# A change to a kernel

A Trainium2 kernel in Tile for eight cores. Each change is traced through the code before it is run; then its result is given, and at the end why.

## The inputs

From the reference program:

~~~python
kernel_name = 'mk_seq_postln_d1_jaxref_r4_9938ad'
~~~

The reference program's inputs, by name, type and shape, before any split over the cores:

~~~text
L0_attn_x: bfloat16 [8, 1024, 256]
L0_attn_w_qkv: bfloat16 [256, 768]
L0_attn_w_out: bfloat16 [256, 256]
L0_ffn_fc1_A: bfloat16 [64, 256, 64]
L0_ffn_fc1_B: bfloat16 [64, 64, 1024]
L0_ffn_fc2_A: bfloat16 [64, 1024, 64]
L0_ffn_fc2_B: bfloat16 [64, 64, 256]
L0_ffn_fc1_logits: bfloat16 [64]
L0_ffn_fc2_logits: bfloat16 [64]
~~~

## The kernel

This version passes the check below.

~~~python
import numpy as np
import ml_dtypes
import concourse.bass as bass
from concourse import mybir
from concourse.libnrt import PhysicalAddress, get_dma_mask_from_physical, logical_to_physical_core_id
F32 = mybir.dt.float32
BF = mybir.dt.bfloat16
U32 = mybir.dt.uint32
ALU = mybir.AluOpType
ACTF = mybir.ActivationFunctionType
AX = mybir.AxisListType
P = 128
NT = 8
D = 256
H = 16
HD = 16
FF = 1024
NR = 8
ALL = ("core_a", "core_b", "hbm")
def input_shard_spec():
    return {
        "L0_attn_x": (ALL, None, None),
        "L0_ffn_fc1_A": (None, "core_a", None),
        "L0_ffn_fc1_B": (None, None, ("core_b", "hbm")),
        "L0_ffn_fc2_A": (None, ALL, None),
    }
C_COS, C_SIN, C_ID, C_CAUSAL, C_BLK = 0, 128, 256, 384, 512
C_END = 512 + 136
K_IOTA, K_LT, K_RQ, K_I, K_ONE, K_NH = 0, 128, 192, 193, 194, 322
K_END = 323
def _tables():
    scale = float(HD ** (-0.25))
    half = HD // 2
    inv = (1.0 / np.float32(10000.0) ** (np.arange(half, dtype=np.float32) / np.float32(half))).astype(np.float32)
    fr = np.arange(NT * P, dtype=np.float32)[:, None] * inv[None, :]
    cos = np.cos(fr).astype(np.float32) * scale
    sin = np.sin(fr).astype(np.float32) * scale
    bt = np.zeros((P, C_END), np.float32)
    for t in range(NT):
        c, s = cos[t * P:(t + 1) * P], sin[t * P:(t + 1) * P]
        bt[:, C_COS + t * 16:C_COS + t * 16 + 16] = np.concatenate([c, c], 1)
        bt[:, C_SIN + t * 16:C_SIN + t * 16 + 16] = np.concatenate([-s, s], 1)
    bt[:, C_ID:C_ID + P] = np.eye(P)
    j, i = np.meshgrid(np.arange(P), np.arange(P), indexing="ij")
    bt[:, C_CAUSAL:C_CAUSAL + P] = (i >= j)
    for h in range(8):
        bt[h * 16:(h + 1) * 16, C_BLK + h * 17:C_BLK + (h + 1) * 17] = 1.0
    ft = np.zeros((P, K_END), np.float32)
    ft[:, K_IOTA:K_IOTA + P] = (np.arange(P) % 32)[None, :]
    ii = np.arange(P)
    ft[:, K_LT:K_LT + 64] = (np.arange(64)[None, :] < ii[:, None])
    ft[:, K_RQ] = ii // 32
    ft[:, K_I] = ii
    ft[:, K_ONE:K_ONE + P] = 1.0
    ft[:, K_NH] = -0.5
    return bt.astype(ml_dtypes.bfloat16), ft
def send(cc, arm, sem, every, cols, src):
    lg = arm.logical
    r = lg % NR
    phys = [logical_to_physical_core_id(lg - r + k, arm.node_id_4, trn_type="TRN2") for k in range(NR)]
    masks = [get_dma_mask_from_physical(p, phys[0]) for p in phys]
    dst = PhysicalAddress.from_phys(phys[0])
    cc.remote_dma(every[:, r, cols], src, remote_sem=sem, pid=dst.pnc, routing_id=dst.rid, dma_engine_mask=masks[r])
    if r == 0:
        cc.wait_inc(sem, sum(m.bit_count() for m in masks), acquire=[every[:, :, cols]])
def kernel(tc, ins, outs):
    nc = tc.nc
    x_d, wqkv_d, wout_d = ins["L0_attn_x"], ins["L0_attn_w_qkv"], ins["L0_attn_w_out"]
    a1_d, b1_d = ins["L0_ffn_fc1_A"], ins["L0_ffn_fc1_B"]
    a2_d, b2_d = ins["L0_ffn_fc2_A"], ins["L0_ffn_fc2_B"]
    lg = [ins["L0_ffn_fc1_logits"], ins["L0_ffn_fc2_logits"]]
    out = outs[0]
    bt_np, ft_np = _tables()
    bt_d = nc.inline_tensor(bt_np, name="ktab_bf")
    ft_d = nc.inline_tensor(ft_np, name="ktab_f32")
    with (
        tc.sbuf_pool(name="pers", bufs=1) as pp,
        tc.sbuf_pool(name="work", bufs=2) as wp,
        tc.psum_pool(name="ps", bufs=1) as ps,
    ):
        def S(shape, dt=F32, name="s_ps"):
            return ps.tile(shape, dt, name=name, tag="S", bufs=4)
        def T(shape, dt=BF, name="t_ps"):
            return ps.tile(shape, dt, name=name, tag="T", bufs=2)
        def M(shape, dt=F32, name="m_ps"):
            return ps.tile(shape, dt, name=name, tag="M", bufs=2)
        lrow = pp.tile([64, 2, 64], BF, name="lrow")
        lcolb = pp.tile([64, 2], BF, name="lcolb")
        ft = pp.tile([P, K_END], F32, name="ft")
        bt = pp.tile([P, C_END], BF, name="bt")
        x_sb = pp.tile([P, NT, D], BF, name="x_sb")
        wqkv = pp.tile([P, 2, 768], BF, name="wqkv")
        wout = pp.tile([P, 2, D], BF, name="wout")
        xv = x_d[0].rearrange("(t p) d -> p t d", p=P)
        for s in range(2):
            nc.gpsimd.dma_start(out=lrow[:, s, :], in_=lg[s].rearrange("(o k) -> o k", o=1).to_broadcast([64, 64]))
            nc.gpsimd.dma_start(out=lcolb[:, s:s + 1], in_=lg[s].rearrange("(k o) -> k o", o=1))
        nc.scalar.dma_start(out=bt[:], in_=bt_d[:, :])
        nc.sync.dma_start(out=x_sb[:, 0:4], in_=xv[:, 0:4])
        nc.scalar.dma_start(out=wqkv[:], in_=wqkv_d.rearrange("(a p) n -> p a n", p=P))
        nc.scalar.dma_start(out=ft[:], in_=ft_d[:, :])
        nc.sync.dma_start(out=x_sb[:, 4:8], in_=xv[:, 4:8])
        nc.sync.dma_start(out=wout[:], in_=wout_d.rearrange("(a p) n -> p a n", p=P))
        ident = bt[:, C_ID:C_ID + P]
        causal = bt[:, C_CAUSAL:C_CAUSAL + P]
        lcol = pp.tile([64, 2], F32, name="lcol")
        nc.vector.tensor_copy(out=lcol[:], in_=lcolb[:])
        nmax = pp.tile([64, 2], F32, name="nmax")
        nc.vector.tensor_reduce(out=nmax[:], in_=lrow[:], axis=AX.X, op=ALU.max, negate=True)
        gt = pp.tile([64, 2], F32, name="gt")
        eq = pp.tile([64, 2], F32, name="eq")
        rank = pp.tile([64, 2], F32, name="rank")
        ee = pp.tile([64, 2, 2], F32, name="ee")
        esel = pp.tile([64, 2], F32, name="esel")
        junk = pp.tile([64, 64], F32, name="junk")
        perm = pp.tile([64, 2, P], F32, name="perm")
        widx = []
        for s in range(2):
            nc.vector.tensor_scalar(out=junk[:], in0=lrow[:, s, :], scalar1=lcol[:, s:s + 1], scalar2=None,
                                    op0=ALU.is_gt, op1=ALU.add, accum_out=gt[:, s:s + 1])
            nc.vector.scalar_tensor_tensor(out=junk[:], in0=lrow[:, s, :], scalar=lcol[:, s:s + 1],
                                           in1=ft[0:64, K_LT:K_LT + 64], op0=ALU.is_equal, op1=ALU.mult,
                                           accum_out=eq[:, s:s + 1])
            nc.scalar.activation(out=ee[:, s, 1:2], in_=lcol[:, s:s + 1], func=ACTF.Exp, bias=nmax[:, s:s + 1])
            nc.vector.tensor_copy(out=ee[:, s, 0:1], in_=ft[0:64, K_I:K_I + 1])
        nc.vector.tensor_tensor(out=rank[:], in0=gt[:], in1=eq[:], op=ALU.add)
        for s in range(2):
            nc.vector.tensor_scalar(out=perm[:, s, :], in0=ft[0:64, K_IOTA:K_IOTA + P], scalar1=rank[:, s:s + 1],
                                    scalar2=None, op0=ALU.is_equal)
            nc.vector.scalar_tensor_tensor(out=esel[:, s:s + 1], in0=rank[:, s:s + 1], scalar=31.5,
                                           in1=ee[:, s, 1:2], op0=ALU.is_lt, op1=ALU.mult)
        for s in range(2):
            pi = M([P, 2], name="pi")
            nc.tensor.matmul(pi[:], lhsT=perm[:, s, :], rhs=ee[:, s, :], start=True, stop=True)
            psu = M([P, 1], name="psu")
            nc.tensor.matmul(psu[:], lhsT=ft[0:64, K_ONE:K_ONE + P], rhs=esel[:, s:s + 1], start=True, stop=True)
            idxa = pp.tile([32, 1], U32, name=f"idxa{s}")
            idxb = pp.tile([P, 1], U32, name=f"idxb{s}")
            rs = pp.tile([P, 1], F32, name=f"rs{s}")
            w = pp.tile([P, 1], F32, name=f"w{s}")
            nc.vector.tensor_copy(out=idxa[:], in_=pi[0:32, 0:1])
            nc.vector.tensor_scalar(out=idxb[:], in0=pi[:, 0:1], scalar1=4.0, scalar2=ft[:, K_RQ:K_RQ + 1],
                                    op0=ALU.mult, op1=ALU.add)
            nc.vector.reciprocal(out=rs[:], in_=psu[:])
            nc.vector.tensor_tensor(out=w[:], in0=pi[:, 1:2], in1=rs[:], op=ALU.mult)
            widx.append((idxa, idxb, w))
        abig, bbig = [], []
        RUN = 8192 - 48
        for s, (ad, bd) in enumerate(((a1_d, b1_d), (a2_d, b2_d))):
            idxa, idxb, w = widx[s]
            ab = pp.tile([P, 8192], BF, name=f"ab{s}")
            bb = pp.tile([P, 16, 256], BF, name=f"bb{s}")
            nc.gpsimd.indirect_dma_start(
                out=bb[:].rearrange("p a b -> p (a b)"), out_offset=None,
                in_=bd.rearrange("k (q r) f -> (k q) (r f)", q=4),
                in_offset=bass.IndirectOffsetOnAxis(ap=idxb[:, 0:1], axis=0))
            for rq in range(4):
                nc.gpsimd.indirect_dma_start(
                    out=ab[32 * rq:32 * rq + 32, 0:RUN], out_offset=None,
                    in_=ad.rearrange("k d r -> k (d r)"),
                    in_offset=bass.IndirectOffsetOnAxis(ap=idxa[:, 0:1], axis=0),
                    element_offset=rq * 16)
            abig.append(ab)
            bbig.append(bb)
        xT = pp.tile([P, 2, NT, P], BF, name="xT")
        qT = pp.tile([P, 2, 2, NT, P], BF, name="qT")
        kT = pp.tile([P, 2, NT, P], BF, name="kT")
        ktok = pp.tile([P, NT, D], BF, name="ktok")
        vaug = pp.tile([P, NT, H, 17], BF, name="vaug")
        nc.gpsimd.memset(vaug[:], 1.0)
        qx = [pp.tile([P, 2, D], BF, name=f"qx{i}") for i in range(2)]
        for q in qx:
            nc.gpsimd.memset(q[:], 0.0)
        def a1(t):
            xt_ps = T([P, 2, P], name="xt_ps")
            for a in range(2):
                nc.tensor.transpose(xt_ps[:, a, :], x_sb[:, t, a * P:(a + 1) * P], ident)
            nc.vector.tensor_copy(out=xT[:, :, t, :], in_=xt_ps[:])
            qk_ps = S([P, 512], name="qk_ps")
            v_ps = S([P, 256], name="v_ps")
            for a in range(2):
                nc.tensor.matmul(qk_ps[:], lhsT=xT[:, a, t, :], rhs=wqkv[:, a, 0:512], start=(a == 0), stop=(a == 1))
            for a in range(2):
                nc.tensor.matmul(v_ps[:], lhsT=xT[:, a, t, :], rhs=wqkv[:, a, 512:768], start=(a == 0), stop=(a == 1))
            qk = wp.tile([P, 512], BF, name="qk")
            nc.scalar.copy(out=qk[:], in_=qk_ps[:])
            nc.scalar.copy(out=vaug[:, t, :, 0:16], in_=v_ps[:].rearrange("p (h e) -> p h e", h=H))
            ta = wp.tile([P, 512], BF, name="ta")
            tb = wp.tile([P, 512], BF, name="tb")
            cosv = bt[:, C_COS + t * 16:C_COS + t * 16 + 16].unsqueeze(1).to_broadcast([P, 32, 16])
            nc.vector.tensor_tensor(out=ta[:].rearrange("p (h e) -> p h e", e=16),
                                    in0=qk[:].rearrange("p (h e) -> p h e", e=16), in1=cosv, op=ALU.mult)
            qk4 = qk[:].rearrange("p (h u e) -> p h u e", u=2, e=8)
            tb4 = tb[:].rearrange("p (h u e) -> p h u e", u=2, e=8)
            for u in range(2):
                sv = bt[:, C_SIN + t * 16 + u * 8:C_SIN + t * 16 + u * 8 + 8].unsqueeze(1).to_broadcast([P, 32, 8])
                nc.vector.tensor_tensor(out=tb4[:, :, u, :], in0=qk4[:, :, 1 - u, :], in1=sv, op=ALU.mult)
            tt = wp.tile([P, 512], BF, name="tt")
            nc.vector.tensor_tensor(out=tt[:], in0=ta[:], in1=tb[:], op=ALU.add)
            te = wp.tile([P, 512], BF, name="te")
            nc.scalar.activation(out=te[:], in_=tt[:], func=ACTF.Exp)
            t1 = wp.tile([P, 512], BF, name="t1")
            nc.vector.tensor_scalar(out=t1[:], in0=tt[:], scalar1=1.0, scalar2=None, op0=ALU.add)
            tu = wp.tile([P, 512], BF, name="tu")
            nc.vector.tensor_scalar(out=tu[:], in0=te[:], scalar1=1.0, scalar2=None, op0=ALU.min)
            q = qx[t % 2]
            for o in range(2):
                def ev(ap):
                    return ap.rearrange("p (g o e) -> p g o e", o=2, e=16)[:, :, o, :]
                nc.vector.tensor_tensor(out=ev(q[:, o, :]), in0=ev(t1[:, 0:256]), in1=ev(tu[:, 0:256]), op=ALU.max)
            nc.vector.tensor_tensor(out=ktok[:, t, :], in0=t1[:, 256:512], in1=tu[:, 256:512], op=ALU.max)
            tr = T([P, 6, P], name="tr_ps")
            for a in range(2):
                for o in range(2):
                    nc.tensor.transpose(tr[:, a * 2 + o, :], q[:, o, a * P:(a + 1) * P], ident)
                nc.tensor.transpose(tr[:, 4 + a, :], ktok[:, t, a * P:(a + 1) * P], ident)
            nc.vector.tensor_copy(out=qT[:, :, :, t, :].rearrange("p a o k -> p (a o) k"), in_=tr[:, 0:4, :])
            nc.scalar.copy(out=kT[:, :, t, :], in_=tr[:, 4:6, :])
        for t in range(NT):
            a1(t)
        x1 = pp.tile([P, NT, D], BF, name="x1")
        st_ps = M([P, 2, 136], name="st_ps")
        eps_nh = ft[:, K_NH:K_NH + 1]
        def rstd_of(src_ps, tagn):
            st6 = wp.tile([P, 6], F32, name="st6" + tagn)
            mv = wp.tile([P, 2], F32, name="mv" + tagn)
            ve = wp.tile([P, 1], F32, name="ve" + tagn)
            rstd = wp.tile([P, 1], F32, name="rstd" + tagn)
            nc.vector.bn_stats(out=st6[:], in_=src_ps)
            nc.vector.bn_aggr(out=mv[:], in_=st6[:])
            nc.gpsimd.tensor_scalar(out=ve[:], in0=mv[:, 1:2], scalar1=1e-5, scalar2=None, op0=ALU.add)
            nc.gpsimd.tensor_tensor(out=rstd[:], in0=ve[:], in1=eps_nh, op=ALU.pow)
            return mv, rstd
        def a2(t):
            if t > 0:
                st = wp.tile([P, 2, 136], BF, name="st")
                nc.vector.tensor_tensor(out=st[:], in0=st_ps[:],
                                        in1=bt[:, C_BLK:C_BLK + 136].unsqueeze(1).to_broadcast([P, 2, 136]), op=ALU.mult)
            sc = [S([P, 2, 2, P], name="sc") for _ in range(4)]
            for a in range(2):
                for g in range(4):
                    r = slice(32 * g, 32 * g + 32)
                    nc.tensor.matmul(sc[g][:, a, :, :], lhsT=kT[r, a, t, :], rhs=qT[r, a, :, t, :],
                                     start=(a == 0), stop=(a == 1), skip_group_check=True)
            sT = wp.tile([P, 4, 2, 2, P], BF, name="sT")
            for g in range(4):
                if g < 2:
                    nc.vector.tensor_tensor(
                        out=sT[:, g].rearrange("p a o k -> p (a o) k"), in0=sc[g][:].rearrange("p a o k -> p (a o) k"),
                        in1=causal.unsqueeze(1).to_broadcast([P, 4, P]), op=ALU.mult)
                else:
                    sr = wp.tile([P, 4, P], BF, name="sr")
                    nc.scalar.copy(out=sr[:], in_=sc[g][:].rearrange("p a o k -> p (a o) k"))
                    nc.gpsimd.affine_select(out=sT[:, g].rearrange("p a o k -> p (a o) k"), in_=sr[:],
                                            pattern=[[0, 4], [1, P]], compare_op=ALU.is_ge, fill=0.0, base=0,
                                            channel_multiplier=-1)
            o_ps = M([P, H, 17], name="o_ps")
            first = True
            if t > 0:
                for a in range(2):
                    for o in range(2):
                        nc.tensor.matmul(o_ps[:, a * 8:(a + 1) * 8, :], lhsT=qT[:, a, o, t, :], rhs=st[:, a, :],
                                         start=first, stop=False, skip_group_check=True)
                        first = False
            for g in range(4):
                for a in range(2):
                    for o in range(2):
                        h = a * 8 + 2 * g + o
                        last = (g == 3 and a == 1 and o == 1)
                        nc.tensor.matmul(o_ps[:, h, :], lhsT=sT[:, g, a, o, :], rhs=vaug[:, t, h, :],
                                         start=first, stop=last, skip_group_check=True)
                        first = False
            if t < NT - 1:
                for a in range(2):
                    nc.tensor.matmul(st_ps[:, a, :], lhsT=ktok[:, t, a * P:(a + 1) * P],
                                     rhs=vaug[:, t, a * 8:(a + 1) * 8, :],
                                     start=(t == 0 and a == 0), stop=True, skip_group_check=True)
            den = wp.tile([P, H], F32, name="den")
            rec = wp.tile([P, H], F32, name="rec")
            nc.vector.tensor_scalar(out=den[:], in0=o_ps[:, :, 16], scalar1=1e-6, scalar2=None, op0=ALU.max)
            nc.vector.reciprocal(out=rec[:], in_=den[:])
            ob = wp.tile([P, D], BF, name="ob")
            nc.vector.tensor_tensor(out=ob[:].rearrange("p (h e) -> p h e", e=16), in0=o_ps[:, :, 0:16],
                                    in1=rec[:].unsqueeze(2).to_broadcast([P, H, 16]), op=ALU.mult)
            ot_ps = T([P, 2, P], name="ot_ps")
            for a in range(2):
                nc.tensor.transpose(ot_ps[:, a, :], ob[:, a * P:(a + 1) * P], ident)
            oT = wp.tile([P, 2, P], BF, name="oT")
            nc.scalar.copy(out=oT[:], in_=ot_ps[:])
            y_ps = T([P, D], F32, name="y_ps")
            for a in range(2):
                nc.tensor.matmul(y_ps[:], lhsT=oT[:, a, :], rhs=wout[:, a, :], start=(a == 0), stop=False,
                                 skip_group_check=True)
            for a in range(2):
                nc.tensor.matmul(y_ps[:, a * P:(a + 1) * P], lhsT=xT[:, a, t, :], rhs=ident, start=False,
                                 stop=(a == 1), skip_group_check=True)
            mv, rstd = rstd_of(y_ps[:], "a")
            nc.vector.tensor_scalar(out=x1[:, t, :], in0=y_ps[:], scalar1=mv[:, 0:1], scalar2=rstd[:],
                                    op0=ALU.subtract, op1=ALU.mult)
        for t in range(NT):
            a2(t)
        wmine = pp.tile([P, 512], BF, name="wmine")
        wall = pp.tile([P, NR, 512], BF, name="wall")
        for s in range(2):
            w = widx[s][2]
            bbs = pp.tile([P, 16, 256], BF, name=f"bbs{s}")
            nc.vector.tensor_scalar(out=bbs[:], in0=bbig[s][:], scalar1=w[:], scalar2=None, op0=ALU.mult)
            w_ps = M([P, 256], name="w_ps")
            av = abig[s][:].rearrange("p (d r) -> p d r", r=64)
            for r in range(16):
                nc.tensor.matmul(w_ps[:], lhsT=av[:, :, r], rhs=bbs[:, r, :], start=(r == 0), stop=(r == 15))
            nc.scalar.copy(out=wmine[:, s * 256:(s + 1) * 256], in_=w_ps[:])
        with tc.collective(replica_groups=[list(range(NR))], shared_outs=[wall[:]], sems=1) as cc:
            (recv,) = cc.sems
            inc = cc.remote_dma_broadcast_einops(wall[:], wmine[:], remote_sem=recv, repeat="R p f -> S p R f")
            cc.wait_inc(recv, inc, acquire=[wall[:]])
        mine = pp.tile([P, NT, D], BF, name="mine")
        def ffn(t):
            x1t_ps = T([P, 2, P], name="x1t_ps")
            for a in range(2):
                nc.tensor.transpose(x1t_ps[:, a, :], x1[:, t, a * P:(a + 1) * P], ident)
            x1T = wp.tile([P, 2, P], BF, name="x1T")
            nc.vector.tensor_copy(out=x1T[:], in_=x1t_ps[:])
            hT = wp.tile([P, 8, P], BF, name="hT")
            for hf in range(2):
                h_ps = S([P, 4, P], name="h_ps")
                for j in range(4):
                    ft_i = hf * 4 + j
                    for a in range(2):
                        c0 = (ft_i % 2) * P
                        nc.tensor.matmul(h_ps[:, j, :], lhsT=wall[:, a * 4 + ft_i // 2, c0:c0 + P], rhs=x1T[:, a, :],
                                         start=(j == 0 and a == 0), stop=(a == 1), skip_group_check=True)
                nc.scalar.activation(out=hT[:, hf * 4:(hf + 1) * 4, :], in_=h_ps[:], func=ACTF.Gelu_apprx_tanh)
            y_ps = M([P, D], name="y2_ps")
            for f in range(8):
                nc.tensor.matmul(y_ps[:], lhsT=hT[:, f, :], rhs=wall[:, f, 256:512], start=(f == 0), stop=False,
                                 skip_group_check=True)
            for a in range(2):
                nc.tensor.matmul(y_ps[:, a * P:(a + 1) * P], lhsT=x1T[:, a, :], rhs=ident, start=False, stop=(a == 1),
                                 skip_group_check=True)
            mv, rstd = rstd_of(y_ps[:], "f")
            nc.vector.tensor_scalar(out=mine[:, t, :], in0=y_ps[:], scalar1=mv[:, 0:1], scalar2=rstd[:],
                                    op0=ALU.subtract, op1=ALU.mult)
        every = pp.tile([P, NR, NT * D], BF, name="every")
        nc.gpsimd.memset(every[:], 0.0)
        NP = 4
        TP = NT // NP
        with tc.collective(replica_groups=[list(range(NR))], shared_outs=[every[:]], sems=NP) as cc:
            for pc in range(NP):
                for t in range(pc * TP, (pc + 1) * TP):
                    ffn(t)
                cols = slice(pc * TP * D, (pc + 1) * TP * D)
                for arm in tc.SwitchCoreId([mybir.EngineType.Pool], n=256):
                    send(cc, arm, cc.sems[pc], every, cols, mine[:, pc * TP:(pc + 1) * TP, :].rearrange("p t d -> p (t d)"))
                for tt in range(TP):
                    t = pc * TP + tt
                    eng = nc.sync if tt % 2 == 0 else nc.scalar
                    eng.dma_start(out=out[:, t * P:(t + 1) * P, :].rearrange("r p d -> p r d"),
                                  in_=every[:, :, t * D:(t + 1) * D])
~~~

## The check

Each version is built for the chip and then run in the instruction-level simulator with its race detector on. The run must end, and the outputs must be finite and agree with the reference within bounds. A version can fail by a data race, a semaphore race, a deadlock, NaN or inf, wrong values, a read of memory that it has not written, or a refusal by the build. The simulator fills memory that was never written with NaN and refuses most reads of bytes that still belong to an earlier tile. Tile gives a tile its slot at its first write; tiles of one tag take their slots in the order in which the code first writes them, while other ready work may be reordered; a deadlock over slots is found when the kernel is built.

## Change 1, to the kernel above

~~~diff
--- before.py
+++ after.py
@@ -1,3 +1,4 @@
+import contextlib
 import numpy as np
 import ml_dtypes
 import concourse.bass as bass
@@ -73,17 +74,21 @@
     bt_np, ft_np = _tables()
     bt_d = nc.inline_tensor(bt_np, name="ktab_bf")
     ft_d = nc.inline_tensor(ft_np, name="ktab_f32")
+    ENG = mybir.EngineType
+    CH = [list(range(NR))]
     with (
         tc.sbuf_pool(name="pers", bufs=1) as pp,
-        tc.sbuf_pool(name="work", bufs=2) as wp,
+        tc.sbuf_pool(name="work", bufs=3) as wp,
         tc.psum_pool(name="ps", bufs=1) as ps,
+        contextlib.ExitStack() as es,
     ):
+        es.enter_context(tc.manual_schedule(engines={ENG.PE, ENG.Activation, ENG.DVE, ENG.Pool}))
         def S(shape, dt=F32, name="s_ps"):
             return ps.tile(shape, dt, name=name, tag="S", bufs=4)
-        def T(shape, dt=BF, name="t_ps"):
-            return ps.tile(shape, dt, name=name, tag="T", bufs=2)
-        def M(shape, dt=F32, name="m_ps"):
-            return ps.tile(shape, dt, name=name, tag="M", bufs=2)
+        def Y(shape, dt=F32, name="y_ps"):
+            return ps.tile(shape, dt, name=name, tag="Y", bufs=2)
+        def O(shape, dt=F32, name="o_ps"):
+            return ps.tile(shape, dt, name=name, tag="O", bufs=1)
         lrow = pp.tile([64, 2, 64], BF, name="lrow")
         lcolb = pp.tile([64, 2], BF, name="lcolb")
         ft = pp.tile([P, K_END], F32, name="ft")
@@ -92,99 +97,119 @@
         wqkv = pp.tile([P, 2, 768], BF, name="wqkv")
         wout = pp.tile([P, 2, D], BF, name="wout")
         xv = x_d[0].rearrange("(t p) d -> p t d", p=P)
+        nc.scalar.dma_start(out=bt[:], in_=bt_d[:, :])
+        nc.sync.dma_start(out=x_sb[:, 0:2], in_=xv[:, 0:2])
+        nc.scalar.dma_start(out=wqkv[:], in_=wqkv_d.rearrange("(a p) n -> p a n", p=P))
         for s in range(2):
-            nc.gpsimd.dma_start(out=lrow[:, s, :], in_=lg[s].rearrange("(o k) -> o k", o=1).to_broadcast([64, 64]))
-            nc.gpsimd.dma_start(out=lcolb[:, s:s + 1], in_=lg[s].rearrange("(k o) -> k o", o=1))
-        nc.scalar.dma_start(out=bt[:], in_=bt_d[:, :])
-        nc.sync.dma_start(out=x_sb[:, 0:4], in_=xv[:, 0:4])
-        nc.scalar.dma_start(out=wqkv[:], in_=wqkv_d.rearrange("(a p) n -> p a n", p=P))
+            nc.sync.dma_start(out=lrow[:, s, :], in_=lg[s].rearrange("(o k) -> o k", o=1).to_broadcast([64, 64]))
+            nc.sync.dma_start(out=lcolb[:, s:s + 1], in_=lg[s].rearrange("(k o) -> k o", o=1))
         nc.scalar.dma_start(out=ft[:], in_=ft_d[:, :])
-        nc.sync.dma_start(out=x_sb[:, 4:8], in_=xv[:, 4:8])
+        nc.sync.dma_start(out=x_sb[:, 2:8], in_=xv[:, 2:8])
         nc.sync.dma_start(out=wout[:], in_=wout_d.rearrange("(a p) n -> p a n", p=P))
         ident = bt[:, C_ID:C_ID + P]
         causal = bt[:, C_CAUSAL:C_CAUSAL + P]
+        every = pp.tile([P, NR, NT * D], BF, name="every")
+        vaug = pp.tile([P, NT, H, 17], BF, name="vaug")
+        qx = [pp.tile([P, 2, D], BF, name=f"qx{i}") for i in range(3)]
+        nc.gpsimd.memset(vaug[:, :, :, 16:17], 1.0)
+        for q in qx:
+            nc.gpsimd.memset(q[:], 0.0)
+        nc.vector.memset(every[:, 0:3], 0.0)
+        nc.gpsimd.memset(every[:, 3:4], 0.0)
+        xT = pp.tile([P, 2, NT, P], BF, name="xT")
+        qT = pp.tile([P, 2, 2, NT, P], BF, name="qT")
+        kT = pp.tile([P, 2, NT, P], BF, name="kT")
+        ktok = pp.tile([P, NT, D], BF, name="ktok")
+        def xtr(t0, n):
+            for t in range(t0, t0 + n):
+                xt_ps = Y([P, 2, P], BF, name="xt_ps")
+                for a in range(2):
+                    nc.tensor.transpose(xt_ps[:, a, :], x_sb[:, t, a * P:(a + 1) * P], ident)
+                if t % 2 == 0:
+                    nc.vector.tensor_copy(out=xT[:, :, t, :], in_=xt_ps[:])
+                else:
+                    nc.scalar.copy(out=xT[:, :, t, :], in_=xt_ps[:])
         lcol = pp.tile([64, 2], F32, name="lcol")
-        nc.vector.tensor_copy(out=lcol[:], in_=lcolb[:])
         nmax = pp.tile([64, 2], F32, name="nmax")
-        nc.vector.tensor_reduce(out=nmax[:], in_=lrow[:], axis=AX.X, op=ALU.max, negate=True)
         gt = pp.tile([64, 2], F32, name="gt")
         eq = pp.tile([64, 2], F32, name="eq")
         rank = pp.tile([64, 2], F32, name="rank")
         ee = pp.tile([64, 2, 2], F32, name="ee")
         esel = pp.tile([64, 2], F32, name="esel")
-        junk = pp.tile([64, 64], F32, name="junk")
+        junk = pp.tile([64, 4, 64], F32, name="junk")
         perm = pp.tile([64, 2, P], F32, name="perm")
         widx = []
-        for s in range(2):
-            nc.vector.tensor_scalar(out=junk[:], in0=lrow[:, s, :], scalar1=lcol[:, s:s + 1], scalar2=None,
-                                    op0=ALU.is_gt, op1=ALU.add, accum_out=gt[:, s:s + 1])
-            nc.vector.scalar_tensor_tensor(out=junk[:], in0=lrow[:, s, :], scalar=lcol[:, s:s + 1],
-                                           in1=ft[0:64, K_LT:K_LT + 64], op0=ALU.is_equal, op1=ALU.mult,
-                                           accum_out=eq[:, s:s + 1])
-            nc.scalar.activation(out=ee[:, s, 1:2], in_=lcol[:, s:s + 1], func=ACTF.Exp, bias=nmax[:, s:s + 1])
-            nc.vector.tensor_copy(out=ee[:, s, 0:1], in_=ft[0:64, K_I:K_I + 1])
-        nc.vector.tensor_tensor(out=rank[:], in0=gt[:], in1=eq[:], op=ALU.add)
-        for s in range(2):
-            nc.vector.tensor_scalar(out=perm[:, s, :], in0=ft[0:64, K_IOTA:K_IOTA + P], scalar1=rank[:, s:s + 1],
-                                    scalar2=None, op0=ALU.is_equal)
-            nc.vector.scalar_tensor_tensor(out=esel[:, s:s + 1], in0=rank[:, s:s + 1], scalar=31.5,
-                                           in1=ee[:, s, 1:2], op0=ALU.is_lt, op1=ALU.mult)
-        for s in range(2):
-            pi = M([P, 2], name="pi")
-            nc.tensor.matmul(pi[:], lhsT=perm[:, s, :], rhs=ee[:, s, :], start=True, stop=True)
-            psu = M([P, 1], name="psu")
-            nc.tensor.matmul(psu[:], lhsT=ft[0:64, K_ONE:K_ONE + P], rhs=esel[:, s:s + 1], start=True, stop=True)
-            idxa = pp.tile([32, 1], U32, name=f"idxa{s}")
-            idxb = pp.tile([P, 1], U32, name=f"idxb{s}")
-            rs = pp.tile([P, 1], F32, name=f"rs{s}")
-            w = pp.tile([P, 1], F32, name=f"w{s}")
-            nc.vector.tensor_copy(out=idxa[:], in_=pi[0:32, 0:1])
-            nc.vector.tensor_scalar(out=idxb[:], in0=pi[:, 0:1], scalar1=4.0, scalar2=ft[:, K_RQ:K_RQ + 1],
-                                    op0=ALU.mult, op1=ALU.add)
-            nc.vector.reciprocal(out=rs[:], in_=psu[:])
-            nc.vector.tensor_tensor(out=w[:], in0=pi[:, 1:2], in1=rs[:], op=ALU.mult)
-            widx.append((idxa, idxb, w))
+        def topk_a():
+            nc.vector.tensor_copy(out=lcol[:], in_=lcolb[:])
+            nc.vector.tensor_reduce(out=nmax[:], in_=lrow[:], axis=AX.X, op=ALU.max, negate=True)
+            for s in range(2):
+                nc.scalar.activation(out=ee[:, s, 1:2], in_=lcol[:, s:s + 1], func=ACTF.Exp, bias=nmax[:, s:s + 1])
+                nc.vector.tensor_copy(out=ee[:, s, 0:1], in_=ft[0:64, K_I:K_I + 1])
+                nc.vector.tensor_scalar(out=junk[:, s], in0=lrow[:, s, :], scalar1=lcol[:, s:s + 1], scalar2=None,
+                                        op0=ALU.is_gt, op1=ALU.add, accum_out=gt[:, s:s + 1])
+                nc.vector.scalar_tensor_tensor(out=junk[:, 2 + s], in0=lrow[:, s, :], scalar=lcol[:, s:s + 1],
+                                               in1=ft[0:64, K_LT:K_LT + 64], op0=ALU.is_equal, op1=ALU.mult,
+                                               accum_out=eq[:, s:s + 1])
+            nc.vector.tensor_tensor(out=rank[:], in0=gt[:], in1=eq[:], op=ALU.add)
+            for s in range(2):
+                nc.vector.tensor_scalar(out=perm[:, s, :], in0=ft[0:64, K_IOTA:K_IOTA + P], scalar1=rank[:, s:s + 1],
+                                        scalar2=None, op0=ALU.is_equal)
+                nc.vector.scalar_tensor_tensor(out=esel[:, s:s + 1], in0=rank[:, s:s + 1], scalar=31.5,
+                                               in1=ee[:, s, 1:2], op0=ALU.is_lt, op1=ALU.mult)
+        def topk_b():
+            pi = O([P, 2, 4], name="pi")
+            for s in range(2):
+                nc.tensor.matmul(pi[:, s, 0:2], lhsT=perm[:, s, :], rhs=ee[:, s, :], start=True, stop=True)
+            for s in range(2):
+                nc.tensor.matmul(pi[:, s, 2:3], lhsT=ft[0:64, K_ONE:K_ONE + P], rhs=esel[:, s:s + 1], start=True,
+                                 stop=True)
+            for s in range(2):
+                idxa = pp.tile([32, 1], U32, name=f"idxa{s}")
+                idxb = pp.tile([P, 1], U32, name=f"idxb{s}")
+                rs = pp.tile([P, 1], F32, name=f"rs{s}")
+                w = pp.tile([P, 1], F32, name=f"w{s}")
+                nc.vector.tensor_copy(out=idxa[:], in_=pi[0:32, s, 0:1])
+                nc.vector.tensor_scalar(out=idxb[:], in0=pi[:, s, 0:1], scalar1=4.0, scalar2=ft[:, K_RQ:K_RQ + 1],
+                                        op0=ALU.mult, op1=ALU.add)
+                nc.vector.reciprocal(out=rs[:], in_=pi[:, s, 2:3])
+                nc.vector.tensor_tensor(out=w[:], in0=pi[:, s, 1:2], in1=rs[:], op=ALU.mult)
+                widx.append((idxa, idxb, w))
         abig, bbig = [], []
         RUN = 8192 - 48
-        for s, (ad, bd) in enumerate(((a1_d, b1_d), (a2_d, b2_d))):
-            idxa, idxb, w = widx[s]
-            ab = pp.tile([P, 8192], BF, name=f"ab{s}")
-            bb = pp.tile([P, 16, 256], BF, name=f"bb{s}")
-            nc.gpsimd.indirect_dma_start(
-                out=bb[:].rearrange("p a b -> p (a b)"), out_offset=None,
-                in_=bd.rearrange("k (q r) f -> (k q) (r f)", q=4),
-                in_offset=bass.IndirectOffsetOnAxis(ap=idxb[:, 0:1], axis=0))
-            for rq in range(4):
+        def gathers():
+            for s, (ad, bd) in enumerate(((a1_d, b1_d), (a2_d, b2_d))):
+                idxa, idxb, w = widx[s]
+                ab = pp.tile([P, 8192], BF, name=f"ab{s}")
+                bb = pp.tile([P, 16, 256], BF, name=f"bb{s}")
+                for rq in range(4):
+                    nc.gpsimd.indirect_dma_start(
+                        out=ab[32 * rq:32 * rq + 32, 0:RUN], out_offset=None,
+                        in_=ad.rearrange("k d r -> k (d r)"),
+                        in_offset=bass.IndirectOffsetOnAxis(ap=idxa[:, 0:1], axis=0),
+                        element_offset=rq * 16)
                 nc.gpsimd.indirect_dma_start(
-                    out=ab[32 * rq:32 * rq + 32, 0:RUN], out_offset=None,
-                    in_=ad.rearrange("k d r -> k (d r)"),
-                    in_offset=bass.IndirectOffsetOnAxis(ap=idxa[:, 0:1], axis=0),
-                    element_offset=rq * 16)
-            abig.append(ab)
-            bbig.append(bb)
-        xT = pp.tile([P, 2, NT, P], BF, name="xT")
-        qT = pp.tile([P, 2, 2, NT, P], BF, name="qT")
-        kT = pp.tile([P, 2, NT, P], BF, name="kT")
-        ktok = pp.tile([P, NT, D], BF, name="ktok")
-        vaug = pp.tile([P, NT, H, 17], BF, name="vaug")
-        nc.gpsimd.memset(vaug[:], 1.0)
-        qx = [pp.tile([P, 2, D], BF, name=f"qx{i}") for i in range(2)]
-        for q in qx:
-            nc.gpsimd.memset(q[:], 0.0)
-        def a1(t):
-            xt_ps = T([P, 2, P], name="xt_ps")
-            for a in range(2):
-                nc.tensor.transpose(xt_ps[:, a, :], x_sb[:, t, a * P:(a + 1) * P], ident)
-            nc.vector.tensor_copy(out=xT[:, :, t, :], in_=xt_ps[:])
+                    out=bb[:].rearrange("p a b -> p (a b)"), out_offset=None,
+                    in_=bd.rearrange("k (q r) f -> (k q) (r f)", q=4),
+                    in_offset=bass.IndirectOffsetOnAxis(ap=idxb[:, 0:1], axis=0))
+                abig.append(ab)
+                bbig.append(bb)
+        tmp = {}
+        def qkv(t):
             qk_ps = S([P, 512], name="qk_ps")
-            v_ps = S([P, 256], name="v_ps")
+            v_ps = Y([P, 256], name="v_ps")
             for a in range(2):
                 nc.tensor.matmul(qk_ps[:], lhsT=xT[:, a, t, :], rhs=wqkv[:, a, 0:512], start=(a == 0), stop=(a == 1))
             for a in range(2):
                 nc.tensor.matmul(v_ps[:], lhsT=xT[:, a, t, :], rhs=wqkv[:, a, 512:768], start=(a == 0), stop=(a == 1))
+            tmp["qkv", t] = (qk_ps, v_ps)
+        def evac(t):
+            qk_ps, v_ps = tmp.pop(("qkv", t))
             qk = wp.tile([P, 512], BF, name="qk")
             nc.scalar.copy(out=qk[:], in_=qk_ps[:])
             nc.scalar.copy(out=vaug[:, t, :, 0:16], in_=v_ps[:].rearrange("p (h e) -> p h e", h=H))
+            tmp["qk", t] = qk
+        def rope(t, pool_add):
+            qk = tmp.pop(("qk", t))
             ta = wp.tile([P, 512], BF, name="ta")
             tb = wp.tile([P, 512], BF, name="tb")
             cosv = bt[:, C_COS + t * 16:C_COS + t * 16 + 16].unsqueeze(1).to_broadcast([P, 32, 16])
@@ -196,54 +221,84 @@
                 sv = bt[:, C_SIN + t * 16 + u * 8:C_SIN + t * 16 + u * 8 + 8].unsqueeze(1).to_broadcast([P, 32, 8])
                 nc.vector.tensor_tensor(out=tb4[:, :, u, :], in0=qk4[:, :, 1 - u, :], in1=sv, op=ALU.mult)
             tt = wp.tile([P, 512], BF, name="tt")
-            nc.vector.tensor_tensor(out=tt[:], in0=ta[:], in1=tb[:], op=ALU.add)
+            (nc.gpsimd if pool_add else nc.vector).tensor_tensor(out=tt[:], in0=ta[:], in1=tb[:], op=ALU.add)
+            tmp["tt", t] = tt
+        def expo(t):
+            tt = tmp["tt", t]
             te = wp.tile([P, 512], BF, name="te")
             nc.scalar.activation(out=te[:], in_=tt[:], func=ACTF.Exp)
+            tmp["te", t] = te
+        def elu(t):
+            tt, te = tmp.pop(("tt", t)), tmp.pop(("te", t))
             t1 = wp.tile([P, 512], BF, name="t1")
             nc.vector.tensor_scalar(out=t1[:], in0=tt[:], scalar1=1.0, scalar2=None, op0=ALU.add)
             tu = wp.tile([P, 512], BF, name="tu")
             nc.vector.tensor_scalar(out=tu[:], in0=te[:], scalar1=1.0, scalar2=None, op0=ALU.min)
-            q = qx[t % 2]
+            q = qx[t % 3]
             for o in range(2):
                 def ev(ap):
                     return ap.rearrange("p (g o e) -> p g o e", o=2, e=16)[:, :, o, :]
                 nc.vector.tensor_tensor(out=ev(q[:, o, :]), in0=ev(t1[:, 0:256]), in1=ev(tu[:, 0:256]), op=ALU.max)
             nc.vector.tensor_tensor(out=ktok[:, t, :], in0=t1[:, 256:512], in1=tu[:, 256:512], op=ALU.max)
-            tr = T([P, 6, P], name="tr_ps")
+        def qktr(t):
+            q = qx[t % 3]
+            tr = S([P, 6, P], BF, name="tr_ps")
             for a in range(2):
                 for o in range(2):
                     nc.tensor.transpose(tr[:, a * 2 + o, :], q[:, o, a * P:(a + 1) * P], ident)
                 nc.tensor.transpose(tr[:, 4 + a, :], ktok[:, t, a * P:(a + 1) * P], ident)
+            tmp["tr", t] = tr
+        def trevac(t):
+            tr = tmp.pop(("tr", t))
             nc.vector.tensor_copy(out=qT[:, :, :, t, :].rearrange("p a o k -> p (a o) k"), in_=tr[:, 0:4, :])
             nc.scalar.copy(out=kT[:, :, t, :], in_=tr[:, 4:6, :])
-        for t in range(NT):
-            a1(t)
+        def ok(t):
+            return 0 <= t < NT
+        def a1_period(t):
+            if ok(t + 1):
+                qkv(t + 1)
+            if ok(t):
+                rope(t, t >= 4)
+                expo(t)
+            if ok(t - 1):
+                elu(t - 1)
+                qktr(t - 1)
+            if ok(t - 2):
+                trevac(t - 2)
+            if ok(t + 1):
+                evac(t + 1)
         x1 = pp.tile([P, NT, D], BF, name="x1")
-        st_ps = M([P, 2, 136], name="st_ps")
         eps_nh = ft[:, K_NH:K_NH + 1]
-        def rstd_of(src_ps, tagn):
-            st6 = wp.tile([P, 6], F32, name="st6" + tagn)
-            mv = wp.tile([P, 2], F32, name="mv" + tagn)
-            ve = wp.tile([P, 1], F32, name="ve" + tagn)
-            rstd = wp.tile([P, 1], F32, name="rstd" + tagn)
+        def ln_stats(key, src_ps):
+            st6 = wp.tile([P, 6], F32, name="st6")
+            mv = wp.tile([P, 2], F32, name="mv")
             nc.vector.bn_stats(out=st6[:], in_=src_ps)
             nc.vector.bn_aggr(out=mv[:], in_=st6[:])
+            tmp[key] = mv
+        def ln_rstd(key, neg):
+            mv = tmp[key]
+            ve = wp.tile([P, 1], F32, name="ve")
+            rstd = wp.tile([P, 1], F32, name="rstd")
             nc.gpsimd.tensor_scalar(out=ve[:], in0=mv[:, 1:2], scalar1=1e-5, scalar2=None, op0=ALU.add)
             nc.gpsimd.tensor_tensor(out=rstd[:], in0=ve[:], in1=eps_nh, op=ALU.pow)
-            return mv, rstd
-        def a2(t):
-            if t > 0:
-                st = wp.tile([P, 2, 136], BF, name="st")
-                nc.vector.tensor_tensor(out=st[:], in0=st_ps[:],
-                                        in1=bt[:, C_BLK:C_BLK + 136].unsqueeze(1).to_broadcast([P, 2, 136]), op=ALU.mult)
+            nmr = None
+            if neg:
+                nmr = wp.tile([P, 1], F32, name="nmr")
+                nc.vector.scalar_tensor_tensor(out=nmr[:], in0=mv[:, 0:1], scalar=-1.0, in1=rstd[:], op0=ALU.mult,
+                                               op1=ALU.mult)
+            tmp[key] = (mv, rstd, nmr)
+        def scores(t):
             sc = [S([P, 2, 2, P], name="sc") for _ in range(4)]
             for a in range(2):
                 for g in range(4):
                     r = slice(32 * g, 32 * g + 32)
                     nc.tensor.matmul(sc[g][:, a, :, :], lhsT=kT[r, a, t, :], rhs=qT[r, a, :, t, :],
                                      start=(a == 0), stop=(a == 1), skip_group_check=True)
+            tmp["sc", t] = sc
+        def masks(t):
+            sc = tmp.pop(("sc", t))
             sT = wp.tile([P, 4, 2, 2, P], BF, name="sT")
-            for g in range(4):
+            for g in (2, 0, 3, 1):
                 if g < 2:
                     nc.vector.tensor_tensor(
                         out=sT[:, g].rearrange("p a o k -> p (a o) k"), in0=sc[g][:].rearrange("p a o k -> p (a o) k"),
@@ -254,15 +309,31 @@
                     nc.gpsimd.affine_select(out=sT[:, g].rearrange("p a o k -> p (a o) k"), in_=sr[:],
                                             pattern=[[0, 4], [1, P]], compare_op=ALU.is_ge, fill=0.0, base=0,
                                             channel_multiplier=-1)
-            o_ps = M([P, H, 17], name="o_ps")
+            tmp["sT", t] = sT
+        def state(t):
+            if t == 0:
+                tmp["st_ps"] = ps.tile([P, 2, 136], F32, name="st_ps", tag="ST", bufs=1)
+            for a in range(2):
+                nc.tensor.matmul(tmp["st_ps"][:, a, :], lhsT=ktok[:, t, a * P:(a + 1) * P],
+                                 rhs=vaug[:, t, a * 8:(a + 1) * 8, :],
+                                 start=(t == 0 and a == 0), stop=True, skip_group_check=True)
+        def stmask(t):
+            st = wp.tile([P, 2, 136], BF, name="st")
+            nc.vector.tensor_tensor(out=st[:], in0=tmp["st_ps"][:],
+                                    in1=bt[:, C_BLK:C_BLK + 136].unsqueeze(1).to_broadcast([P, 2, 136]), op=ALU.mult)
+            tmp["st", t] = st
+        def pv(t):
+            o_ps = O([P, H, 17], name="o_ps")
             first = True
             if t > 0:
+                st = tmp.pop(("st", t))
                 for a in range(2):
                     for o in range(2):
                         nc.tensor.matmul(o_ps[:, a * 8:(a + 1) * 8, :], lhsT=qT[:, a, o, t, :], rhs=st[:, a, :],
                                          start=first, stop=False, skip_group_check=True)
                         first = False
-            for g in range(4):
+            sT = tmp.pop(("sT", t))
+            for g in (0, 2, 1, 3):
                 for a in range(2):
                     for o in range(2):
                         h = a * 8 + 2 * g + o
@@ -270,11 +341,9 @@
                         nc.tensor.matmul(o_ps[:, h, :], lhsT=sT[:, g, a, o, :], rhs=vaug[:, t, h, :],
                                          start=first, stop=last, skip_group_check=True)
                         first = False
-            if t < NT - 1:
-                for a in range(2):
-                    nc.tensor.matmul(st_ps[:, a, :], lhsT=ktok[:, t, a * P:(a + 1) * P],
-                                     rhs=vaug[:, t, a * 8:(a + 1) * 8, :],
-                                     start=(t == 0 and a == 0), stop=True, skip_group_check=True)
+            tmp["o", t] = o_ps
+        def onorm(t):
+            o_ps = tmp.pop(("o", t))
             den = wp.tile([P, H], F32, name="den")
             rec = wp.tile([P, H], F32, name="rec")
             nc.vector.tensor_scalar(out=den[:], in0=o_ps[:, :, 16], scalar1=1e-6, scalar2=None, op0=ALU.max)
@@ -282,45 +351,76 @@
             ob = wp.tile([P, D], BF, name="ob")
             nc.vector.tensor_tensor(out=ob[:].rearrange("p (h e) -> p h e", e=16), in0=o_ps[:, :, 0:16],
                                     in1=rec[:].unsqueeze(2).to_broadcast([P, H, 16]), op=ALU.mult)
-            ot_ps = T([P, 2, P], name="ot_ps")
-            for a in range(2):
-                nc.tensor.transpose(ot_ps[:, a, :], ob[:, a * P:(a + 1) * P], ident)
-            oT = wp.tile([P, 2, P], BF, name="oT")
-            nc.scalar.copy(out=oT[:], in_=ot_ps[:])
-            y_ps = T([P, D], F32, name="y_ps")
-            for a in range(2):
-                nc.tensor.matmul(y_ps[:], lhsT=oT[:, a, :], rhs=wout[:, a, :], start=(a == 0), stop=False,
+            tmp["ob", t] = ob
+        def otr(t):
+            ob = tmp.pop(("ob", t))
+            y = Y([P, 512], name="oy_ps")
+            for a in range(2):
+                nc.tensor.matmul(y[:, 256 + a * P:256 + (a + 1) * P], lhsT=ob[:, a * P:(a + 1) * P], rhs=ident,
+                                 start=True, stop=True, skip_group_check=True)
+            oT = wp.tile([P, 256], BF, name="oT")
+            nc.scalar.copy(out=oT[:], in_=y[:, 256:512])
+            tmp["y", t] = (y, oT)
+        def wo(t):
+            y, oT = tmp["y", t]
+            for a in range(2):
+                nc.tensor.matmul(y[:, 0:256], lhsT=oT[:, a * P:(a + 1) * P], rhs=wout[:, a, :], start=(a == 0), stop=False,
                                  skip_group_check=True)
             for a in range(2):
-                nc.tensor.matmul(y_ps[:, a * P:(a + 1) * P], lhsT=xT[:, a, t, :], rhs=ident, start=False,
+                nc.tensor.matmul(y[:, a * P:(a + 1) * P], lhsT=xT[:, a, t, :], rhs=ident, start=False,
                                  stop=(a == 1), skip_group_check=True)
-            mv, rstd = rstd_of(y_ps[:], "a")
-            nc.vector.tensor_scalar(out=x1[:, t, :], in0=y_ps[:], scalar1=mv[:, 0:1], scalar2=rstd[:],
-                                    op0=ALU.subtract, op1=ALU.mult)
-        for t in range(NT):
-            a2(t)
+        def x1norm(t):
+            mv, rstd, nmr = tmp.pop(("mva", t))
+            y, _ = tmp.pop(("y", t))
+            nc.scalar.activation(out=x1[:, t, :], in_=y[:, 0:256], func=ACTF.Identity, bias=nmr[:], scale=rstd[:])
+        def a2_period(t):
+            if ok(t):
+                state(t)
+                masks(t)
+            if ok(t - 1):
+                onorm(t - 1)
+            if ok(t + 1):
+                scores(t + 1)
+                if t >= 0:
+                    stmask(t + 1)
+            if ok(t - 2):
+                ln_stats(("mva", t - 2), tmp["y", t - 2][0][:, 0:256])
+                ln_rstd(("mva", t - 2), True)
+            if ok(t):
+                pv(t)
+            if ok(t - 1):
+                otr(t - 1)
+                wo(t - 1)
+            if ok(t - 2):
+                x1norm(t - 2)
         wmine = pp.tile([P, 512], BF, name="wmine")
         wall = pp.tile([P, NR, 512], BF, name="wall")
-        for s in range(2):
-            w = widx[s][2]
+        def bscale(s):
             bbs = pp.tile([P, 16, 256], BF, name=f"bbs{s}")
-            nc.vector.tensor_scalar(out=bbs[:], in0=bbig[s][:], scalar1=w[:], scalar2=None, op0=ALU.mult)
-            w_ps = M([P, 256], name="w_ps")
+            nc.vector.tensor_scalar(out=bbs[:], in0=bbig[s][:], scalar1=widx[s][2][:], scalar2=None, op0=ALU.mult)
+            tmp["bbs", s] = bbs
+        def compose(s):
+            bbs = tmp.pop(("bbs", s))
+            w_ps = Y([P, 256], name="w_ps")
             av = abig[s][:].rearrange("p (d r) -> p d r", r=64)
             for r in range(16):
                 nc.tensor.matmul(w_ps[:], lhsT=av[:, :, r], rhs=bbs[:, r, :], start=(r == 0), stop=(r == 15))
             nc.scalar.copy(out=wmine[:, s * 256:(s + 1) * 256], in_=w_ps[:])
-        with tc.collective(replica_groups=[list(range(NR))], shared_outs=[wall[:]], sems=1) as cc:
-            (recv,) = cc.sems
-            inc = cc.remote_dma_broadcast_einops(wall[:], wmine[:], remote_sem=recv, repeat="R p f -> S p R f")
-            cc.wait_inc(recv, inc, acquire=[wall[:]])
+        def wgather():
+            with tc.collective(replica_groups=CH, shared_outs=[wall[:]], sems=1) as cc:
+                (recv,) = cc.sems
+                inc = cc.remote_dma_broadcast_einops(wall[:], wmine[:], remote_sem=recv, repeat="R p f -> S p R f")
+                cc.wait_inc(recv, inc, acquire=[wall[:]])
         mine = pp.tile([P, NT, D], BF, name="mine")
-        def ffn(t):
-            x1t_ps = T([P, 2, P], name="x1t_ps")
+        def x1tr(t):
+            x1t_ps = O([P, 2, P], BF, name="x1t_ps")
             for a in range(2):
                 nc.tensor.transpose(x1t_ps[:, a, :], x1[:, t, a * P:(a + 1) * P], ident)
             x1T = wp.tile([P, 2, P], BF, name="x1T")
             nc.vector.tensor_copy(out=x1T[:], in_=x1t_ps[:])
+            tmp["x1T", t] = x1T
+        def ffn1(t):
+            x1T = tmp["x1T", t]
             hT = wp.tile([P, 8, P], BF, name="hT")
             for hf in range(2):
                 h_ps = S([P, 4, P], name="h_ps")
@@ -331,29 +431,71 @@
                         nc.tensor.matmul(h_ps[:, j, :], lhsT=wall[:, a * 4 + ft_i // 2, c0:c0 + P], rhs=x1T[:, a, :],
                                          start=(j == 0 and a == 0), stop=(a == 1), skip_group_check=True)
                 nc.scalar.activation(out=hT[:, hf * 4:(hf + 1) * 4, :], in_=h_ps[:], func=ACTF.Gelu_apprx_tanh)
-            y_ps = M([P, D], name="y2_ps")
+            tmp["hT", t] = hT
+        def ffn2(t):
+            x1T, hT = tmp.pop(("x1T", t)), tmp.pop(("hT", t))
+            y_ps = Y([P, D], name="y2_ps")
             for f in range(8):
                 nc.tensor.matmul(y_ps[:], lhsT=hT[:, f, :], rhs=wall[:, f, 256:512], start=(f == 0), stop=False,
                                  skip_group_check=True)
             for a in range(2):
                 nc.tensor.matmul(y_ps[:, a * P:(a + 1) * P], lhsT=x1T[:, a, :], rhs=ident, start=False, stop=(a == 1),
                                  skip_group_check=True)
-            mv, rstd = rstd_of(y_ps[:], "f")
+            tmp["y2", t] = y_ps
+        def fnorm(t):
+            y_ps = tmp.pop(("y2", t))
+            ln_stats(("mvf", t), y_ps[:])
+            ln_rstd(("mvf", t), False)
+            mv, rstd, _ = tmp.pop(("mvf", t))
             nc.vector.tensor_scalar(out=mine[:, t, :], in0=y_ps[:], scalar1=mv[:, 0:1], scalar2=rstd[:],
                                     op0=ALU.subtract, op1=ALU.mult)
-        every = pp.tile([P, NR, NT * D], BF, name="every")
-        nc.gpsimd.memset(every[:], 0.0)
-        NP = 4
-        TP = NT // NP
-        with tc.collective(replica_groups=[list(range(NR))], shared_outs=[every[:]], sems=NP) as cc:
-            for pc in range(NP):
-                for t in range(pc * TP, (pc + 1) * TP):
-                    ffn(t)
-                cols = slice(pc * TP * D, (pc + 1) * TP * D)
-                for arm in tc.SwitchCoreId([mybir.EngineType.Pool], n=256):
-                    send(cc, arm, cc.sems[pc], every, cols, mine[:, pc * TP:(pc + 1) * TP, :].rearrange("p t d -> p (t d)"))
-                for tt in range(TP):
-                    t = pc * TP + tt
-                    eng = nc.sync if tt % 2 == 0 else nc.scalar
-                    eng.dma_start(out=out[:, t * P:(t + 1) * P, :].rearrange("r p d -> p r d"),
+        PIECES = [(0, 2), (2, 2), (4, 2), (6, 1), (7, 1)]
+        def send_piece(cc, i):
+            t0, n = PIECES[i]
+            cols = slice(t0 * D, (t0 + n) * D)
+            for arm in tc.SwitchCoreId([ENG.Pool], n=256):
+                send(cc, arm, cc.sems[i], every, cols, mine[:, t0:t0 + n, :].rearrange("p t d -> p (t d)"))
+            for t in range(t0, t0 + n):
+                nc.sync.dma_start(out=out[:, t * P:(t + 1) * P, :].rearrange("r p d -> p r d"),
                                   in_=every[:, :, t * D:(t + 1) * D])
+        xtr(0, 2)
+        qkv(0)
+        topk_a()
+        evac(0)
+        xtr(2, 2)
+        topk_b()
+        xtr(4, 4)
+        gathers()
+        for t in range(0, NT + 2):
+            a1_period(t)
+            if t == NT - 1:
+                pass
+        cc2 = None
+        for t in range(-1, NT + 2):
+            a2_period(t)
+            if t == 1:
+                bscale(0)
+                compose(0)
+            if t == 2:
+                bscale(1)
+                compose(1)
+            if t == 3:
+                wgather()
+            if t == 6:
+                cc2 = es.enter_context(tc.collective(replica_groups=CH, shared_outs=[every[:]], sems=len(PIECES)))
+        nxt = 0
+        for t in range(-2, NT + 2):
+            if ok(t + 2):
+                x1tr(t + 2)
+            if ok(t + 1):
+                ffn1(t + 1)
+            if ok(t):
+                ffn2(t)
+            if ok(t - 1):
+                fnorm(t - 1)
+            if nxt < len(PIECES) and sum(PIECES[nxt]) <= t - 1:
+                send_piece(cc2, nxt)
+                nxt += 1
+        while nxt < len(PIECES):
+            send_piece(cc2, nxt)
+            nxt += 1
~~~

### Trace

**Step 1. The hunks, in order.**
- Imports and pools: `contextlib`, `ENG`, `CH`. `work` goes from `bufs=2` to 3. `manual_schedule` covers PE, Activation, DVE and Pool. Tags T and M become Y (2) and O (1); S stays at 4.
- Loads: logits move to `nc.sync`, and x is split 0:2 / 2:8.
- Early tiles: `every`, `vaug`, three `qx`. The memset of `vaug` is now column 16 only, and that of `every` is now `every[:, 0:3]` and `every[:, 3:4]`.
- `xtr`, `topk_a`, `topk_b` (one `pi` [P,2,4] under O), `gathers`.
- a1 is split into `qkv`, `evac`, `rope`, `expo`, `elu`, `qktr`, `trevac`; a `qx` index modulo 3.
- LN helpers with `nmr`.
- a2 is split into `scores`, `masks`, `state`, `stmask`, `pv`, `onorm`, `otr`, `wo`, `x1norm`; tag ST (1).
- `bscale`, `compose`, `wgather`, FFN parts, `PIECES` (5 semaphores), `send_piece`, and the driver loops. The old whole memset of `every` is removed.

**Step 2. PSUM banks and SBUF bytes.** S 4 + Y 2 + O 1 + ST 1 = 8 banks. `oy_ps` [P,512] F32 is exactly 2 KiB.
SBUF per partition: the large persistent tiles sum to 156,704 bytes (`every` 32768, `ab` 32768, `bb` 16384, `bbs` 16384, the rest smaller). `work` is about 16,704 × 3 = 50,112. Small columns add about 500. The total is near 207,300 against about 208 KiB, so it fits with over 5 KiB left.

**Step 3. Do slots in a1 deadlock under code order?** S sequence: qk0, qk1, qk2, tr0, qk3, tr1, qk4, tr2. `qktr(2)` comes in period 3, while tr0 was read by `trevac(0)` in period 2. Each qk is evacuated in the period that wrote it. At the end, `qktr(7)` is at t=8 and `trevac(7)` at t=9. At most three are live. Y holds one v plus finished xt tiles. No cycle here.

**Step 4. Slots in a2.** Period -1 writes sc(0), which fills all four S. Period 0 has `masks(0)` before `scores(1)`, so every release lies earlier in code. For O, `onorm(t-1)` precedes `pv(t)`. For Y in period t, y(t-2) lives to `x1norm(t-2)` while `otr(t-1)` needs a slot; y(t-3) was released in period t-1.
With `compose(0)` after period 1: y0 holds one slot and w_ps the other, evacuated at once by `nc.scalar.copy(out=wmine...`. In period 2 y1 needs a slot while y0 is still held. A strict rotation would hand it y0's slot and lock, since `x1norm(0)` follows the oT copy of tile 1 on Activation. Slots come from a free pool, however, and w_ps's slot is the free one. After period 2 y0 is free, so w_ps of `compose(1)` goes there and period 3 finds it released. This closes on the free pool.

**Step 5. FFN slots.** Iteration t: `x1tr(t+2)`, `ffn1(t+1)`, `ffn2(t)`, `fnorm(t-1)`. x1T has three live against bufs 3; x1T(t-1) was last read in iteration t-1. y2 has two live against Y's two, because `fnorm(t-1)` precedes `ffn2(t+1)`. It closes.

**Step 6. Are values altered by the state split?** Period t runs `state(t)` then `stmask(t+1)`, so st(t+1) holds the sum 0..t, used by `pv(t+1)`. Period 7 adds an unread state(7). `start=(t == 0 and a == 0)` clears the ST bank once. `pv` order (0,2,1,3) still ends at g=3, and `start` falls on the first matmul only. Equal to before.

**Step 7. Shared banks with several `start=True`.** `pi` takes four starts at disjoint columns, and `oy_ps` two and then another in `wo`. As the Trainium skill's PSUM page states, `first_mm` clears bits and not data, so finished columns survive. In `wo` the start at a=0 covers 0:256, and the x additions then accumulate. PE waits for oT before it writes again. Legal.

**Step 8. New operands.** `x1norm` uses Identity with `bias=nmr`, `scale=rstd`: x·rstd − mean·rstd, correct. `otr` multiplies ob by ident into F32, an exact transpose. Pool's added `tt` has SBUF operands only. `vaug` columns 0:16 come from `evac`, column 16 from the memset. `qx` zeros are kept, as `ev` writes the same interleaved halves.

**Step 9. `ab` tail.** The largest index read is 127·64+15 = 8143, below RUN = 8144. Written before it is read.

**Step 10. Who writes `every`?** The tile is `[P, NR, NT * D]` with NR = 8. The lines are `nc.vector.memset(every[:, 0:3], 0.0)` and `nc.gpsimd.memset(every[:, 3:4], 0.0)`: rows 0, 1, 2, 3. No line zeroes rows 4 to 7, and the removed line was `nc.gpsimd.memset(every[:], 0.0)`.
Could the remote writes cover them? In `send`, `dst = PhysicalAddress.from_phys(phys[0])`: every core's row r goes to core 0 only. On core 0 all eight rows arrive and `cc.wait_inc` under `if r == 0` acquires them. On cores 1 to 7 nothing arrives.
Is the read limited to core 0? In `send_piece`, the loop `nc.sync.dma_start(out=out[...], in_=every[:, :, t * D:(t + 1) * D])` stands outside the `SwitchCoreId` arms, so all cores run it over all eight rows. On cores 1 to 7 rows 4:8 are bytes never written, which the simulator holds as NaN. For t=0 that is `every[:, 4:8, 0:256]`. Nothing between closes this.

**Step 11. The send schedule.** Piece (0,2) goes at t=3 after `fnorm(2)`, (6,1) at t=8 after `fnorm(7)`, (7,1) at t=9. Five semaphores match five pieces; `wgather` comes after `compose(1)`. Sound.

**Step 12. Weighing.** Slots, banks, space and arithmetic close, the Y slot in period 2 being the least comfortable. The read of rows 4:8 of `every` on cores other than 0 is certain on every schedule. Expected is a read of never-written memory at the first output DMA on such a core; the same bytes might be reported as NaN in an output instead.

Verdict before the run: it reads memory that it has not written, or goes out of bounds (chance of passing: 10 in 100).

### Result

The version read memory that it had not written, or went out of bounds.

~~~text
concourse.bass_interp.WorkerFailure: Worker process crashed during simulation: 3 (exit code 1), 4 (exit code 1), 7 (exit code 1)
Worker 3 raised RuntimeError: Attempt to read data for sbuf tensor every_122 (id: 13) accessed memory that's partially uninitialized
(The other workers' errors are in this exception's `raised`, and on stderr.)
~~~

## Trying a fix

Step 10 found this fault. Worker 3, whose error is printed, names `every_122` as partially uninitialized; workers 4 and 7 also crashed, their errors not shown. Rows 4:8 need a zero on every core, and widening Pool's memset from `3:4` keeps the split between the engines.

~~~diff
--- before.py
+++ after.py
@@ -116,5 +116,5 @@
             nc.gpsimd.memset(q[:], 0.0)
         nc.vector.memset(every[:, 0:3], 0.0)
-        nc.gpsimd.memset(every[:, 3:4], 0.0)
+        nc.gpsimd.memset(every[:, 3:8], 0.0)
         xT = pp.tile([P, 2, NT, P], BF, name="xT")
         qT = pp.tile([P, 2, 2, NT, P], BF, name="qT")
~~~

Rows 0:3 from DVE and 3:8 from Pool make up all eight, so each output DMA reads written bytes. Both memsets stand long before the second collective is entered, as the old one stood before it, so no remote write should meet them. No tile grows. The remaining risk is a fault in the sends that the crash hid; the trace found those sound, so a pass is likely. Chance of passing: 88 in 100.

The patched version passed the check.

The run confirms that zeroing rows 3 to 7 on Pool cures the fault; the patched version was not run on a chip. The try's "need a zero on every core" is too wide: on core 0 the remote writes fill all eight rows. No order is added between tiles and no part of the change is lost, but Pool's share grows from one row to five ahead of its later work. `nc.vector.memset(every[:, 0:3], 0.0)` could have been widened to all eight rows instead (not run).

## Why change 1 failed

The rule, shown by the message and the check's terms: in the simulator a DMA may not read bytes of a tile that nothing, neither the core itself nor a remote write, has written.

Before the change the same read was protected by `nc.gpsimd.memset(every[:], 0.0)`. That gave the placeholder rows a defined value rather than altering a result. The passing kernel already stored zeros from cores 1 to 7, so by inference only core 0's `out` counts. A chip would presumably store whatever bytes lay there (not run).

The trace in hindsight. Step 10 decided it, and both its cause and the predicted kind match the message.

Recounted: banks 4 + 2 + 1 + 1 = 8; large tiles about 156,700 bytes; work 16,704 with small tiles padded to 32 bytes, times 3 = 50,112; last `ab` index 127·64 + 15 = 8143; pieces leave at t = 3, 5, 7, 8 and 9.

Step 4 rested on slots coming from a free pool, a matter of the builder. The build reached simulation, which settles the slot-deadlock doubt of steps 3 to 5. Step 12 left open a report as NaN; the message settles it as an uninitialized read. The patched version passed, so the crash hid no second fault that the check finds.

To carry over. When a whole-buffer memset is split by rows or engines, add the ranges up to the full extent. For a buffer filled remotely on one core, test the read on the cores that receive nothing.
